# A change to a kernel

A Trainium2 kernel in raw Bass. Each change is traced through the code before it is run; then its result is given, and at the end why.

## The inputs

The reference program's inputs, by name, type and shape:

~~~text
x: float32 [4, 1024, 1024]
fside_BxSxS_0: float32 [4, 1024, 1024]
cond_512: float32 [4, 256]
L0_cond_w: float32 [1024]
L0_cond_u: float32 [1024]
L0_ffn_workspace: float32 [16, 1024]
L0_ffn_compete_w: float32 [16, 1024]
L0_ffn_compete_b: float32 [16]
L0_ffn_write_w: float32 [1024, 1024]
L0_ffn_write_b: float32 [1024]
L0_ffn_in_proj_w: float32 [3072, 1024]
L0_ffn_in_proj_b: float32 [3072]
L0_ffn_out_proj_w: float32 [1024, 1024]
L0_ffn_out_proj_b: float32 [1024]
L0_ffn_ig_w: float32 [1, 1024]
L0_ffn_ig_b: float32 [1]
L0_ffn_norm_pre_w: float32 [1024]
L0_ffn_norm_post_w: float32 [1024]
~~~

## The kernel

This version passes the check below. Parts that the changes do not touch are left out, as marked.

~~~python
import concourse.bass as bass
from concourse import mybir
from contextlib import ExitStack
fp32 = mybir.dt.float32
bf16 = mybir.dt.bfloat16
ALU = mybir.AluOpType
ACT = mybir.ActivationFunctionType
AXX = mybir.AxisListType.X
P = 128
B, T, C = 4, 1024, 1024
TD = 256
S, K = 16, 4
H = C // 64
NC = C // P
NT = B * NC
BS = B * S
HS = H * S
HP = H // 2
Q = 4
TQ = T // Q
EXP_CAP = 10686474581524.463
ER_CAP = 2.0 ** 62
BIG = 3.0e38
SCALE = 0.125
def wait(eng, sem, count):
    if not (isinstance(count, int) and count <= 0):
        eng.wait_ge(sem, count)
def exists(n):
    return not isinstance(n, int) or 0 <= n < NT
# ... lines 30 to 38 left out
def build(nc, xT, kT, x, cond, w_cols, u_cols, work_t, cw_cols, npre_cols, cb_col, wr_T, wr_b, wq, wk_T,
          wv_T, bq_cols, bk_cols, bv_cols, wo_T, wo_b, npost, out):
    with ExitStack() as ctx:
        def sb(name, shape, dt=fp32):
            return ctx.enter_context(nc.sbuf_tensor(name, shape, dt))
        def sem(name):
            return ctx.enter_context(nc.semaphore(name))
        x0T_d = nc.dram_tensor("x0T_scratch", [NT, P, T], fp32).ap()
        x1T_d = nc.dram_tensor("x1T_scratch", [NT, P, C], fp32).ap()
        A_d = nc.dram_tensor("A_scratch", [B, HP, P, NC * 32], fp32).ap()
        Bm_d = nc.dram_tensor("B_scratch", [B, 2, P, C], fp32).ap()
        sb_d = nc.dram_tensor("score_bias_scratch", [B, HP, 32], fp32).ap()
        xres = sb("xres", [P, NT, NC, P])
        ident = sb("ident", [P, P])
        cwz = sb("cwz", [P, NC, 32])
        cws = sb("cws", [P, 2, 32])
# ... lines 55 to 64 left out
        cbcol = sb("cbcol", [BS, 1])
        bqc = sb("bqc", [P, HP])
        bkc = sb("bkc", [P, HP])
        bvc = sb("bvc", [P, HP])
        nprec = sb("nprec", [P, NC])
        top8 = sb("top8", [BS, 24])
        hstat = sb("hstat", [P, 4])
        work = sb("work", [P, 18944])
        def cut(at, n):
            return work[:, at:at + n]
        banks = [ctx.enter_context(nc.psum_tensor(f"bank{i}", [P, 2 * 512], fp32)) for i in range(4)]
# ... lines 76 to 83 left out
        def csem(name):
            cond_sems.append(cond_ctx.enter_context(nc.semaphore(name)))
            return cond_sems[-1]
# ... lines 87 to 90 left out
        with nc.Block() as block:
            @block.sync
            def _(sp):
                sp.dma_start(kbuf[0], kT[0, :, :]).then_inc(k_in[0], 16)
                sp.dma_start(condb.rearrange("p (b d) -> p b d", b=B),
                             cond.rearrange("(o b) d -> o b d", o=1).broadcast_to([P, B, TD])).then_inc(cin, 16)
                for dst, src in ((wcol[:], w_cols), (ucol[:], u_cols), (cwraw, cw_cols), (nprec[:], npre_cols),
                                 (cbcol[:], cb_col), (bqc[:], bq_cols), (bkc[:], bk_cols), (bvc[:], bv_cols)):
                    sp.dma_start(dst, src).then_inc(cin, 16)
                sp.dma_start(rbuf[0], xT[0, :, :]).then_inc(r_in[0], 16)
                sp.dma_start(kbuf[1], kT[1, :, :]).then_inc(k_in[1], 16)
            @block.gpsimd
            def _(pool):
                nc.gpsimd.memset(ident[:], 0.0).then_inc(c_id, 1)
                nc.gpsimd.memset(fold[:], 0.0).then_inc(c_id, 1)
                nc.gpsimd.memset(ones_row, 1.0).then_inc(c_id, 1)
                pool.wait_ge(c_id, 3)
                nc.gpsimd.affine_select(out=ident[:], in_=ident[:], compare_op=ALU.not_equal, fill=1.0, base=0,
                                        pattern=[[-1, P]], channel_multiplier=1).then_inc(c_id, 1)
                for q in range(Q):
                    nc.gpsimd.affine_select(out=fold[:], in_=fold[:], compare_op=ALU.not_equal, fill=1.0,
                                            base=-32 * q, pattern=[[-1, S]], channel_multiplier=1).then_inc(c_id, 1)
                    pool.wait_ge(c_id, 5 + q)
            @block.vector
            def _(dve):
                n = [0]
                def step(ins):
                    n[0] += 1
                    ins.then_inc(c_dve, 1)
                    dve.wait_ge(c_dve, n[0])
                step(nc.vector.memset(tiny[:, 0:1], -1e-8))
                step(nc.vector.memset(tiny[:, 1:2], 1e-8))
                step(nc.vector.memset(tiny[:, 2:4], 1e-6))
                step(nc.vector.memset(cwz[:], 0.0))
                step(nc.vector.memset(sumsq_w[:], 0.0))
                step(nc.vector.memset(sumsq_w[:, S:S + 1], 1.0))
                step(nc.vector.memset(head0_row[0], 0.0))
                step(nc.vector.memset(head0_row[0].rearrange("o (b r) -> o b r", b=B)[:, :, 0:S], 1.0))
                step(nc.vector.memset(top8[:, 8:16], BIG))
                dve.wait_ge(cin, 9 * 16)
                step(nc.vector.tensor_reduce(small[:, 0:4], condb.rearrange("p (b d) -> p b d", b=B), AXX, ALU.add))
                step(nc.vector.tensor_tensor(cwz[:, :, 0:S], cwraw.rearrange("p (c s) -> p c s", c=NC),
                                             nprec[:].rearrange("p (c o) -> p c o", o=1).broadcast_to([P, NC, S]),
                                             ALU.mult))
                dve.wait_ge(c_act, 3)
                step(nc.vector.tensor_scalar(small[:, 8:12], small[:, 4:8], 1.0, None, ALU.add))
                step(nc.vector.reciprocal(small[:, 12:16], small[:, 8:12]))
                step(nc.vector.tensor_scalar(small[:, 16:20], small[:, 12:16], 0.5, 0.5, ALU.mult, ALU.add))
                step(nc.vector.tensor_scalar(small[:, 20:24], small[:, 12:16], 0.2, 0.8, ALU.mult, ALU.add))
                half = small[:, 16:20].rearrange("p (b o) -> p b o", o=1).broadcast_to([P, B, NC])
                g4 = small[:, 20:24].rearrange("p (b o) -> p b o", o=1).broadcast_to([P, B, NC])
                step(nc.vector.tensor_tensor(decay[:], wcol[:].rearrange("p (b c) -> p b c", b=B), half, ALU.mult))
                step(nc.vector.tensor_copy(gain[:], g4))
                step(nc.vector.memset(head0_row[1], 0.0))
                step(nc.vector.memset(head0_row[1].rearrange("o (b r) -> o b r", b=B)[:, :, 0:S], 1.0))
            @block.scalar
            def _(act):
                nc.scalar.preload_act_table_set("natural_log_exp_and_others")
                act.wait_ge(cin, 9 * 16)
                nc.scalar.activation(wcol[:], wcol[:], ACT.Exp).then_inc(c_act, 1)
                act.wait_ge(c_act, 1)
                nc.scalar.activation(wcol[:], wcol[:], ACT.Exp, scale=-1.0).then_inc(c_act, 1)
                act.wait_ge(c_dve, 10)
                nc.scalar.activation(small[:, 4:8], small[:, 0:4], ACT.Exp, scale=-1.0).then_inc(c_act, 1)
# ... lines 155 to 165 left out
        lgacc = cut(17408, B * TQ).rearrange("p (b t) -> p b t", b=B)
        ps_num = banks[0:2]
        ps_nat = banks[2]
        ps_lg = banks[3]
        x0_out = csem("x0_out")
        ek_raw, eu_raw, er_raw = csem("ek_raw"), csem("eu_raw"), csem("er_raw")
# ... lines 172 to 178 left out
        with nc.Block() as block:
            @block.sync
            def _(sp):
                def body(n, p):
                    if exists(n + 1) and not (isinstance(n, int) and n == 0):
                        wait(sp, dv_used, n)
                        sp.dma_start(kbuf[1 - p], kT[n + 1, :, :]).then_inc(k_in[1 - p], 16)
                    if exists(n) and not (isinstance(n, int) and n == 0):
                        wait(sp, s_ok, n - 1)
                        sp.dma_start(rbuf[p], xT[n, :, :]).then_inc(r_in[p], 16)
                    if exists(n - 2):
                        wait(sp, x0_ok, n - 1)
                        sp.dma_start(x0T_d[n - 2, :, :], x0T).then_inc(x0_out, 16)
                over_tiles(sp, body, 2)
                sp.wait_ge(x0_out, 16 * NT)
            @block.scalar
            def _(act):
                act.wait_ge(c_dve, 19)
                def exps(n, p):
                    wait(act, k_in[p], (n // 2 + 1) * 16)
                    wait(act, ek_ok, n)
                    nc.scalar.activation(ekr, kbuf[p], ACT.Exp).then_inc(ek_raw, 1)
                    wait(act, delta_ok, n)
                    nc.scalar.activation(eur, kbuf[p], ACT.Exp, bias=ucol[:, bass.ds(n, 1)]).then_inc(eu_raw, 1)
                nc.scalar.preload_act_table_set("natural_log_exp_and_others")
                exps(0, 0)
                def body(n, p):
                    if exists(n - 1):
                        wait(act, er_ok, n)
                        nc.scalar.activation(rbuf[1 - p], rbuf[1 - p], ACT.Ln, bias=1.0).then_inc(l1_ok, 1)
                        wait(act, den_ok, n)
                        d = den[1 - p]
                        nc.scalar.activation(d, d, ACT.Relu, bias=tiny[:, 0:1]).then_inc(guard_ok, 1)
                        wait(act, guard_ok, n)
                        nc.scalar.activation(d, d, ACT.Ln, bias=tiny[:, 1:2]).then_inc(l2_ok, 1)
                    if exists(n):
                        wait(act, r_in[p], (n // 2 + 1) * 16)
                        nc.scalar.activation(rbuf[p], rbuf[p], ACT.Exp, scale=-1.0).then_inc(er_raw, 1)
                    if exists(n - 2):
                        wait(act, x0_ok, n - 1)
                        wait(act, lg_ok, n - 2)
                        nc.scalar.activation(sq, x0T, ACT.Square).then_inc(sq_ok, 1)
                        nc.scalar.activation(cws[:, p, :], cwz[:, (n - 2) % NC, :], ACT.Copy).then_inc(cws_ok, 1)
                    if exists(n + 1):
                        exps(n + 1, 1 - p)
                    if exists(n - 1):
                        wait(act, s_ok, n)
                        nc.scalar.activation(den[1 - p], den[1 - p], ACT.Exp, scale=-1.0).then_inc(y_ok, 1)
                    if exists(n - 2):
                        wait(act, nat_ok, n - 1)
                        nc.scalar.activation(xres[:, n - 2, :, :].rearrange("p a c -> p (a c)"), ps_nat[:, :],
                                             ACT.Copy).then_inc(nat_ev, 1)
                over_tiles(act, body, 2)
            @block.vector
            def _(dve):
                nc.vector.memset(lgacc, 0.0).then_inc(lg_zero, 1)
                def body(n, p):
                    if exists(n):
                        wait(dve, ek_raw, n + 1)
                        wait(dve, df_ok, n)
                        nc.vector.tensor_scalar(ek, ekr, EXP_CAP, None, ALU.min).then_inc(ek_ok, 1)
                    if exists(n - 3):
                        wait(dve, lg_ok, n - 2)
                        if isinstance(n, int) and n == 3:
                            dve.wait_ge(lg_zero, 1)
                        wait(dve, lg_add, n - 3)
                        acc = lgacc[:, (n - 3) // NC, :]
                        nc.vector.tensor_tensor(acc, ps_lg[:, 0:TQ], acc, ALU.add).then_inc(lg_add, 1)
                    if exists(n):
                        wait(dve, ek_ok, n + 1)
                        wait(dve, nb_ok, n)
                        nc.vector.tensor_tensor(ekv, ek, kbuf[p], ALU.mult).then_inc(ekv_ok, 1)
                        wait(dve, eu_raw, n + 1)
                        wait(dve, den_ok, n - 1)
                        nc.vector.scalar_tensor_tensor(delta[p], eur, EXP_CAP, ek, ALU.min, ALU.subtract)\
                            .then_inc(delta_ok, 1)
                    if exists(n - 2):
                        wait(dve, y_ok, n - 1)
                        wait(dve, num_ok, n - 1)
                        wait(dve, x0_out, (n - 2) * 16)
                        wait(dve, lg_ok, n - 2)
                        wait(dve, nat_ok, n - 2)
                        g = gain[:].rearrange("p b c -> p (b c)")[:, bass.ds(n - 2, 1)]
                        nc.vector.scalar_tensor_tensor(x0T, ps_num[p][:, :], g, den[p], ALU.mult, ALU.mult)\
                            .then_inc(x0_ok, 1)
                    if exists(n):
                        dec = decay[:].rearrange("p b c -> p (b c)")[:, bass.ds(n, 1)].broadcast_to([P, T])
                        wait(dve, sum1_ok, n)
                        nc.vector.tensor_tensor_scan(db[:, ::-1], dec, ek[:, ::-1], 0.0, ALU.mult, ALU.add)\
                            .then_inc(db_ok, 1)
                        wait(dve, x0_ok, n - 1)
                        nc.vector.tensor_tensor_scan(den[p], dec, ek, 0.0, ALU.mult, ALU.add).then_inc(df_ok, 1)
                        wait(dve, ekv_ok, n + 1)
                        wait(dve, num_ok, n)
                        nc.vector.tensor_tensor_scan(nf, dec, ekv, 0.0, ALU.mult, ALU.add).then_inc(nf_ok, 1)
                        nc.vector.tensor_tensor_scan(nb[:, ::-1], dec, ekv[:, ::-1], 0.0, ALU.mult, ALU.add)\
                            .then_inc(nb_ok, 1)
                        wait(dve, er_raw, n + 1)
                        nc.vector.tensor_scalar(rbuf[p], rbuf[p], ER_CAP, None, ALU.min).then_inc(er_ok, 1)
                over_tiles(dve, body, 3)
            @block.gpsimd
            def _(pool):
                def body(n, p):
                    if exists(n):
                        wait(pool, delta_ok, n + 1)
                        nc.gpsimd.tensor_tensor(kbuf[p], delta[p], kbuf[p], ALU.mult).then_inc(dv_ok, 1)
                    if exists(n - 1):
                        wait(pool, l1_ok, n)
                        wait(pool, l2_ok, n)
                        nc.gpsimd.tensor_tensor(den[1 - p], den[1 - p], rbuf[1 - p], ALU.add).then_inc(s_ok, 1)
                    if exists(n):
                        wait(pool, df_ok, n + 1)
                        wait(pool, db_ok, n + 1)
                        nc.gpsimd.tensor_tensor(den[p], den[p], db, ALU.add).then_inc(sum1_ok, 1)
                        wait(pool, sum1_ok, n + 1)
                        nc.gpsimd.tensor_tensor(den[p], den[p], delta[p], ALU.add).then_inc(den_ok, 1)
                over_tiles(pool, body, 1)
            @block.tensor
            def _(pe):
                pe.wait_ge(c_id, 8)
                def body(n, p):
                    def numerator(v, have, used, k):
                        wait(pe, have, n + 1)
                        for h in range(2):
                            cols = slice(512 * h, 512 * h + 512)
                            last = nc.tensor.matmul(ps_num[p][:, cols], ident[:], v[:, cols], start=(k == 0),
                                                    stop=(k == 2), skip_group_check=True)
                        if used:
                            last.then_inc(used, 1)
                    if exists(n - 2):
                        wait(pe, x0_ok, n - 1)
                        wait(pe, nat_ev, n - 2)
                        for tc in range(NC):
                            last = nc.tensor.transpose(ps_nat[:, tc * P:(tc + 1) * P], x0T[:, tc * P:(tc + 1) * P],
                                                       ident[:])
                        last.then_inc(nat_ok, 1)
                    if exists(n):
                        numerator(kbuf[p], dv_ok, dv_used, 0)
                    if exists(n - 2):
                        wait(pe, sq_ok, n - 1)
                        wait(pe, cws_ok, n - 1)
                        wait(pe, lg_add, n - 2)
                        for k, (w, v) in enumerate(((cws[:, p, :], x0T), (sumsq_w[:], sq))):
                            for q in range(Q):
                                last = nc.tensor.matmul(ps_lg[32 * q:32 * q + 32, 0:TQ], w,
                                                        v[:, q * TQ:(q + 1) * TQ], start=(k == 0), stop=(k == 1))
                        last.then_inc(lg_ok, 1)
                    if exists(n):
                        numerator(nf, nf_ok, None, 1)
                        numerator(nb, nb_ok, num_ok, 2)
                over_tiles(pe, body, 2)
        CH = C // 2
        ring = [cut(at, 4096).rearrange("p (a c) -> p a c", a=4) for at in (0, 4096, 10240)]
        lgT, repl, ew = cut(10240, 1032), cut(11272, 1032), cut(12304, T)
        WTz = cut(8192, 1024).rearrange("p (t b s) -> p t b s", t=NC, b=B)
        Xb = cut(9216, C)
        XbT = cut(14336, NC * BS).rearrange("p (c s) -> p c s", c=NC)
        wbb, tsum = cut(14848, CH), cut(15360, CH)
        nat = [cut(14336, CH), cut(14848, CH)]
        kkz = cut(8192, 1024).rearrange("p (h b s) -> p h b s", h=HP, b=B)
        vvz = cut(9216, 1024).rearrange("p (h b s) -> p h b s", h=HP, b=B)
        stageA = [cut(14336 + 512 * i, 512) for i in range(4)]
        stageB = [cut(8192, 1024)[64 * i:64 * i + 64, :] for i in (0, 1)]
        Amat = cut(10240, 4096).rearrange("p (i h x) -> p i h x", i=2, h=HP)
        Bmat = [cut(at, 2048).rearrange("p (i x) -> p i x", i=2) for at in (14336, 0)]
        sbias = sb("sbias", [P, 2, HS])
        bias_in = [sem("score_bias_in_0"), sem("score_bias_in_1")]
        lognat = cut(16384, NC * BS).rearrange("p (t x) -> p t x", t=NC)
        wsT = cut(16384, NC * BS).rearrange("p (c x) -> p c x", c=NC)
        ws, npb = cut(16896, CH), cut(17920, C)
        brows = cut(17408, CH)
        sbrow, obrow = [brows[0:1, :], brows[32:33, :]], [brows[64:65, :], brows[96:97, :]]
        head_sems, tail_sems = {}, {}
        def stage_sem(held, name):
            if name not in held:
                held[name] = sem(name)
            return held[name]
        def load_bias(sp, t, b):
            wait(sp, bias_in[t], 16 * b)
            sp.dma_start(sbias[:, b % 2, :], sb_d[b:b + 1, :, :].rearrange("o h r -> o (h r)").broadcast_to([P, HS]))\
                .then_inc(bias_in[t], 16)
        xTb = [cut(2048 + 1024 * i, 1024).rearrange("p (c t) -> p c t", c=NC) for i in (0, 1)]
        xT_in = [[sem(f"xT_in_{t}_even"), sem(f"xT_in_{t}_odd")] for t in range(2)]
        def load_x(sp, t, b, tc, m, p):
            if t == 0:
                src = x0T_d[b * NC:(b + 1) * NC, :, bass.ds(tc * P, P)].rearrange("c p t -> p c t")
            else:
                src = x1T_d[m, :, :].rearrange("p (c t) -> p c t", c=NC)
            sp.dma_start(xTb[p], src).then_inc(xT_in[t][p], 16)
        def head(t):
            def hsem(name):
                return stage_sem(head_sems, f"head_{name}")
            c_in, st_s = hsem("rows_in"), hsem("bias_out")
            w_in = [hsem(f"weights_in_{i}") for i in range(3)]
            st_a = [hsem(f"A_out_{i}") for i in range(4)]
            st_b = [hsem("B_out_even"), hsem("B_out_odd")]
            if t == 0:
                lgt_ps, nat_rstd, nat_ln, lognat_ok = (
                    hsem(x) for x in ("lgt_ps", "nat_rstd", "nat_ln", "lognat_ok"))
            lgT_ps, lgT_ok, dtop, sel_ok, repl_ok = (hsem(x) for x in ("lgT_ps", "lgT_ok", "top", "sel", "repl"))
            e4_ok, e_ok, mask_ok, w_ok, wt_ps = (hsem(x) for x in ("e4", "e", "mask", "W", "WT_ps"))
            wtz0, wtz_ok, xb_ps, xb_a, xb_d = (hsem(x) for x in ("WTz0", "WTz", "Xb_ps", "Xb_act", "Xb_dve"))
            xbt_ps, xbt_ok, wr_ps, t1_ok, t2_ok = (hsem(x) for x in ("XbT_ps", "XbT", "write_ps", "t1", "t2"))
            ssq_ok, ln_ok, rs_ok, ws_ok, wst_ps = (hsem(x) for x in ("ssq", "ln", "rstd", "ws", "wsT_ps"))
            wsT_ok, kk_ps, kz, kk_ok, vv_ps, vv_ok = (hsem(x) for x in ("wsT", "kk_ps", "kkz0", "kk", "vv_ps", "vv"))
            ss_ps, kn_ok, vn_ok, kt_ps, vt_ps = (hsem(x) for x in ("ssq_ps", "kk_nat", "vv_nat", "kkT_ps", "vvT_ps"))
            prod_ps, ev_a, ev_d, sb_ps, sb_ok = (hsem(x) for x in ("prod_ps", "ev_act", "ev_dve", "sb_ps", "sb"))
            psA, psB, psX, ps3 = banks[0], banks[1], banks[3], banks[2]
            psC, psK = ps3[:, 0:512], ps3[:, 512:1024]
            psW, psT = psB[:, 0:512], psB[:, 512:1024]
            def prod(i):
                return banks[(0, 3)[i % 2] if i < HP else (0, 3, 1, 2)[i % 4]]
            def wait_product(eng, i, copies=3):
                if i >= 0:
                    eng.wait_ge(ev_d if i % 2 else ev_a,
                                2 * (i // 2 + 1) if i < HP else HP + 3 * ((i - HP) // 2) + copies)
            with nc.Block() as block:
                @block.sync
                def _(sp):
                    def piece(slot, w, i):
                        sp.dma_start(ring[slot], w[:, 4 * i:4 * i + 4, :]).then_inc(w_in[slot], 16)
                    piece(0, wr_T, 0)
                    piece(1, wr_T, 1)
                    if t == 0:
                        sp.wait_ge(lgt_ps, 1)
                        for h in range(2):
                            half = slice(CH * h, CH * h + CH)
                            sp.dma_start(obrow[h], wo_b[half].rearrange("(o c) -> o c", o=1)).then_inc(c_in, 16)
                            sp.dma_start(ws[64 * h:64 * h + 64, :], work_t[:, half]).then_inc(c_in, 16)
                        sp.dma_start(npb, npost.rearrange("(o c) -> o c", o=1).broadcast_to([P, C])).then_inc(c_in, 16)
                    for h in range(2):
                        sp.dma_start(wbb[64 * h:64 * h + 64, :], wr_b[CH * h:CH * h + CH]
                                     .rearrange("(o c) -> o c", o=1).broadcast_to([BS, CH])).then_inc(c_in, 16)
                    for slot, w, i, free, count in ((2, wk_T, 0, wt_ps, 1), (0, wk_T, 1, wr_ps, 1),
                                                    (1, wv_T, 0, wr_ps, 2), (2, wv_T, 1, kk_ps, 1),
                                                    (0, wq, 0, kk_ps, 2), (1, wq, 1, vv_ps, 1)):
                        sp.wait_ge(free, count)
                        piece(slot, w, i)
                    sp.wait_ge(sb_ok, 2)
                    for h in range(2):
                        sp.dma_start(sb_d[:, 4 * h:4 * h + 4, :].rearrange("(o b) h s -> o h b s", o=1),
                                     sbrow[h].rearrange("o (h b s) -> o h b s", h=4, b=B)).then_inc(st_s, 16)
                    for i in range(HP):
                        wait_product(sp, i)
                        sp.dma_start(A_d[2:B, i, :, :].rearrange("b p x -> p b x"),
                                     stageA[i % 4].rearrange("p (b x) -> p b x", b=2)).then_inc(st_a[i % 4], 16)
                        if i in (3, HP - 1):
                            piece(i // 4, wo_T, i // 4)
                    sp.wait_ge(st_s, 32)
                    load_bias(sp, t, 0)
                    for i in range(HP, 2 * HP):
                        k, r32 = (i - HP) // 4, (i - HP) % 4 * 32
                        wait_product(sp, i, 1)
                        for b in range(2, B):
                            sp.dma_start(Bm_d[b, k, r32:r32 + 32, :], stageB[i % 2][32 * b - 64:32 * b - 32, :])\
                                .then_inc(st_b[i % 2], 16)
                        if i == HP + 3:
                            load_bias(sp, t, 1)
                            for m in range(2):
                                load_x(sp, t, 0, m, m, m)
                    for i in range(4):
                        sp.wait_ge(st_a[i], 16 * 2)
                    sp.wait_ge(st_b[0], 16 * 8)
                    sp.wait_ge(st_b[1], 16 * 8)
                    sp.wait_ge(bias_in[t], 16 * 2)
                @block.tensor
                def _(pe):
                    if t == 0:
                        for i in range(2 * B):
                            last = nc.tensor.transpose(psA[:, i * P:(i + 1) * P],
                                                       lgacc[:, i // 2, (i % 2) * P:(i % 2 + 1) * P], ident[:])
                        last.then_inc(lgt_ps, 1)
                        pe.wait_ge(lognat_ok, B)
                    for c in range(NC):
                        last = nc.tensor.transpose(psB[0:BS, c * P:(c + 1) * P], lognat[:, c, :], ident[:])
                    last.then_inc(lgT_ps, 1)
                    pe.wait_ge(w_ok, 1)
                    for c in range(NC):
                        last = nc.tensor.transpose(psC[:, c * BS:(c + 1) * BS], ew[0:BS, c * P:(c + 1) * P],
                                                   ident[0:BS, 0:BS])
                    last.then_inc(wt_ps, 1)
                    pe.wait_ge(wtz_ok, 1)
                    for c in range(NC):
                        for h in range(2):
                            for b in range(B):
                                last = nc.tensor.matmul(
                                    psX[32 * b:32 * b + 32, 512 * h:512 * h + 512], WTz[:, c, b, :],
                                    xres[:, b * NC + 4 * h:b * NC + 4 * h + 4, c, :],
                                    start=(c == 0), stop=(c == NC - 1), skip_group_check=True)
                    last.then_inc(xb_ps, 1)
                    pe.wait_ge(xb_a, 1)
                    pe.wait_ge(xb_d, 1)
                    for c in range(NC):
                        last = nc.tensor.transpose(psA[:, c * P:(c + 1) * P], Xb[:, c * P:(c + 1) * P], ident[:])
                    last.then_inc(xbt_ps, 1)
                    pe.wait_ge(xbt_ok, 1)
                    def project(ps, xT, i, slot, done):
                        for c in range(4 * i, 4 * i + 4):
                            for q in range(Q):
                                last = nc.tensor.matmul(
                                    ps[32 * q:32 * q + 32, :], xT[:, c, 32 * (q % 2):32 * (q % 2) + 32],
                                    ring[slot][:, c % 4, CH * (q // 2):CH * (q // 2) + CH],
                                    start=(c == 0), stop=(c == NC - 1), skip_group_check=True)
                        last.then_inc(done, 1)
                    def unfold(ps, src, done):
                        for j in range(4):
                            last = nc.tensor.transpose(ps[:, j * P:(j + 1) * P], src[:, j * P:(j + 1) * P], ident[:])
                        last.then_inc(done, 1)
                    for i in range(2):
                        pe.wait_ge(w_in[i], 16)
                        project(psW, XbT, i, i, wr_ps)
                    pe.wait_ge(ssq_ok, 1)
                    for h in range(2):
                        for k in range(2):
                            last = nc.tensor.matmul(psT[64 * h:64 * h + 64, 0:1], ident[:, 64 * k:64 * k + 64],
                                                    hstat[:, 0:1], start=(k == 0), stop=(k == 1),
                                                    skip_group_check=True)
                    last.then_inc(ss_ps, 1)
                    pe.wait_ge(ws_ok, 2)
                    unfold(psC, ws, wst_ps)
                    pe.wait_ge(wsT_ok, 1)
                    for i, slot, loads in ((0, 2, 1), (1, 0, 2)):
                        pe.wait_ge(w_in[slot], 16 * loads)
                        project(psK, wsT, i, slot, kk_ps)
                    for i, slot in ((0, 1), (1, 2)):
                        pe.wait_ge(w_in[slot], 16 * 2)
                        project(psC, wsT, i, slot, vv_ps)
                        if i == 0:
                            pe.wait_ge(kn_ok, 1)
                            unfold(psT, nat[0], kt_ps)
                    pe.wait_ge(kk_ok, 4)
                    for hp in range(HP):
                        r0 = 32 * (hp // 4)
                        last = nc.tensor.matmul(psK[r0:r0 + 1, hp % 4 * P:(hp % 4 + 1) * P], bqc[:, hp:hp + 1],
                                                kkz[:, hp, :, :], start=True, stop=True)
                    last.then_inc(sb_ps, 1)
                    pe.wait_ge(vn_ok, 1)
                    unfold(psW, nat[1], vt_ps)
                    for i in range(2 * HP):
                        hp, slot = i % HP, i % HP // 4
                        ps = prod(i)
                        if i < HP + 2:
                            wait_product(pe, i - 2)
                        elif i >= HP + 4:
                            wait_product(pe, i - 4)
                        if i % 4 == 0:
                            pe.wait_ge(w_in[slot], 16 * (3 + i // HP))
                        if i < HP:
                            for c in range(NC):
                                last = nc.tensor.matmul(ps[:, c * P:(c + 1) * P],
                                                        ring[slot][:, hp % 4, c * P:(c + 1) * P], kkz[:, hp, :, :],
                                                        start=True, stop=True)
                        else:
                            pe.wait_ge(vv_ok, 4)
                            for h in range(2):
                                cols = slice(512 * h, 512 * h + 512)
                                last = nc.tensor.matmul(ps[:, cols], vvz[:, hp, :, :], ring[slot][:, hp % 4, cols],
                                                        start=True, stop=(hp > 0))
                                if hp == 0:
                                    last = nc.tensor.matmul(ps[:, cols], head0_row[h], obrow[h],
                                                            start=False, stop=True)
                        last.then_inc(prod_ps, 1)
                def copy_product(eng, copy, i):
                    eng.wait_ge(prod_ps, i + 1)
                    done, ps = ev_d if i % 2 else ev_a, prod(i)
                    if i < HP:
                        new = ps[:, :].rearrange("p (c b r) -> p b c r", c=NC, b=B)
                        copy(Amat[:, :, i, :].rearrange("p b (c r) -> p b c r", c=NC), new[:, 0:2, :, :])\
                            .then_inc(done, 1)
                        wait(eng, st_a[i % 4], 16 * (i // 4))
                        copy(stageA[i % 4].rearrange("p (b c r) -> p b c r", b=2, c=NC), new[:, 2:B, :, :])\
                            .then_inc(done, 1)
                    else:
                        k, r32 = (i - HP) // 4, (i - HP) % 4 * 32
                        wait(eng, st_b[i % 2], 32 * ((i - HP) // 2))
                        copy(stageB[i % 2], ps[64:P, :]).then_inc(done, 1)
                        if i < HP + 2:
                            for j in range(4):
                                eng.wait_ge(st_a[j], 16 * 2)
                        for b in range(2):
                            copy(Bmat[k][r32:r32 + 32, b, :], ps[32 * b:32 * b + 32, :]).then_inc(done, 1)
                @block.gpsimd
                def _(pool):
                    for s in cond_sems if t == 0 else tail_sems.values():
                        pool.sem_clear(s)
                @block.scalar
                def _(act):
                    nc.scalar.preload_act_table_set("natural_log_exp_and_others")
                    if t == 0:
                        act.wait_ge(lgt_ps, 1)
                        ss = psA[:, :].rearrange("p (g q r) -> p g q r", g=2 * B, q=Q)[:, :, :, S]
                        sm = small[:].rearrange("p (g q) -> p g q", g=2 * B)
                        nc.scalar.activation(sm, ss, ACT.Ln, bias=tiny[:, 2:3], scale=1.0 / C).then_inc(nat_ln, 1)
                        act.wait_ge(nat_ln, 1)
                        nc.scalar.activation(small[:], small[:], ACT.Exp, scale=-0.5).then_inc(nat_rstd, 1)
                    act.wait_ge(lgT_ps, 1)
                    nc.scalar.activation(lgT[0:BS, 0:T], psB[0:BS, :], ACT.Identity, bias=cbcol[:]).then_inc(lgT_ok, 1)
                    act.wait_ge(sel_ok, 2)
                    nc.scalar.activation(top8[:, 16:20], top8[:, 0:4], ACT.Exp, bias=top8[:, 20:21],
                                         accum_out=top8[:, 21:22]).then_inc(e4_ok, 1)
                    nc.scalar.activation(ew[0:BS, :], lgT[0:BS, 0:T], ACT.Exp, bias=top8[:, 20:21]).then_inc(e_ok, 1)
                    act.wait_ge(xb_ps, 1)
                    nc.scalar.activation(Xb[:, 0:512], psX[:, 0:512], ACT.Copy).then_inc(xb_a, 1)
                    act.wait_ge(t2_ok, 1)
                    nc.scalar.activation(nat[0], tsum, ACT.Square, accum_out=hstat[:, 0:1]).then_inc(ssq_ok, 1)
                    act.wait_ge(ss_ps, 1)
                    nc.scalar.activation(hstat[:, 1:2], psT[:, 0:1], ACT.Ln, bias=tiny[:, 2:3], scale=1.0 / C)\
                        .then_inc(ln_ok, 1)
                    act.wait_ge(ln_ok, 1)
                    nc.scalar.activation(hstat[:, 2:3], hstat[:, 1:2], ACT.Exp, scale=-0.5).then_inc(rs_ok, 1)
                    act.wait_ge(kk_ps, 2)
                    nc.scalar.activation(nat[0], psK, ACT.Copy).then_inc(kn_ok, 1)
                    act.wait_ge(vv_ps, 2)
                    nc.scalar.activation(nat[1], psC, ACT.Copy).then_inc(vn_ok, 1)
                    for i in range(0, 16, 2):
                        copy_product(act, lambda o, x: nc.scalar.activation(o, x, ACT.Copy), i)
                @block.vector
                def _(dve):
                    nc.vector.memset(WTz, 0.0).then_inc(wtz0, 1)
                    nc.vector.memset(lgT[0:BS, T:T + 4], BIG).then_inc(wtz0, 1)
                    if t == 0:
                        dve.wait_ge(nat_rstd, 1)
                        for b in range(B):
                            src = psA[:, b * 256:(b + 1) * 256].rearrange("p (h q r) -> p h q r", h=2, q=Q)
                            rst = small[:, b * 8:(b + 1) * 8].rearrange("p (h q o) -> p h q o", h=2, o=1)
                            dst = lognat[:, :, b * S:(b + 1) * S].rearrange("p (q h) s -> p h q s", h=2)
                            nc.vector.tensor_tensor(dst, src[:, :, :, 0:S], rst.broadcast_to([P, 2, Q, S]),
                                                    ALU.mult).then_inc(lognat_ok, 1)
                    dve.wait_ge(lgT_ok, 1)
                    nc.vector.max(top8[:, 0:8], lgT[0:BS, 0:T]).then_inc(dtop, 1)
                    dve.wait_ge(dtop, 1)
                    nc.vector.tensor_copy(top8[:, 8:12], top8[:, 0:4]).then_inc(sel_ok, 1)
                    nc.vector.tensor_scalar(top8[:, 20:21], top8[:, 0:1], -1.0, None, ALU.mult).then_inc(sel_ok, 1)
                    dve.wait_ge(sel_ok, 1)
                    dve.wait_ge(wtz0, 2)
                    nc.vector.match_replace(repl[0:BS, 0:T + 4], top8[:, 8:16], lgT[0:BS, 0:T + 4], -BIG)\
                        .then_inc(repl_ok, 1)
                    dve.wait_ge(repl_ok, 1)
                    nc.vector.tensor_tensor(repl[0:BS, 0:T], repl[0:BS, 0:T], lgT[0:BS, 0:T], ALU.not_equal)\
                        .then_inc(mask_ok, 1)
                    dve.wait_ge(e4_ok, 1)
                    nc.vector.reciprocal(top8[:, 22:23], top8[:, 21:22]).then_inc(mask_ok, 1)
                    dve.wait_ge(mask_ok, 2)
                    dve.wait_ge(e_ok, 1)
                    nc.vector.scalar_tensor_tensor(ew[0:BS, :], repl[0:BS, 0:T], top8[:, 22:23], ew[0:BS, :],
                                                   ALU.mult, ALU.mult).then_inc(w_ok, 1)
                    dve.wait_ge(wt_ps, 1)
                    nc.vector.tensor_copy(WTz[:, :, :, 0:S], psC.rearrange("p (t b s) -> p t b s", t=NC, b=B))\
                        .then_inc(wtz_ok, 1)
                    dve.wait_ge(c_in, 16 * (7 if t == 0 else 2))
                    nc.vector.tensor_tensor(wbb, wbb, ws, ALU.add).then_inc(t1_ok, 1)
                    dve.wait_ge(xb_ps, 1)
                    nc.vector.tensor_copy(Xb[:, 512:1024], psX[:, 512:1024]).then_inc(xb_d, 1)
                    dve.wait_ge(xbt_ps, 1)
                    nc.vector.tensor_copy(XbT.rearrange("p c (b s) -> p c b s", b=B),
                                          psA[:, :].rearrange("p (c b r) -> p c b r", c=NC, b=B)[:, :, :, 0:S])\
                        .then_inc(xbt_ok, 1)
                    nc.vector.memset(cut(8192, 2048), 0.0).then_inc(kz, 1)
                    dve.wait_ge(wr_ps, 2)
                    dve.wait_ge(t1_ok, 1)
                    nc.vector.tensor_tensor(tsum, psW, wbb, ALU.add).then_inc(t2_ok, 1)
                    dve.wait_ge(rs_ok, 1)
                    for h in range(2):
                        rows = slice(64 * h, 64 * h + 64)
                        nc.vector.scalar_tensor_tensor(ws[rows, :], tsum[rows, :], hstat[rows, 2:3],
                                                       npb[rows, CH * h:CH * h + CH], ALU.mult, ALU.mult)\
                            .then_inc(ws_ok, 1)
                    dve.wait_ge(wst_ps, 1)
                    nc.vector.tensor_copy(wsT.rearrange("p (h j) x -> p j h x", h=2),
                                          psC.rearrange("p (j h x) -> p j h x", j=4, h=2)).then_inc(wsT_ok, 1)
                    dve.wait_ge(kz, 1)
                    for ps, z, bias, have, done in ((psT, kkz, bkc, kt_ps, kk_ok), (psW, vvz, bvc, vt_ps, vv_ok)):
                        dve.wait_ge(have, 1)
                        for h in range(2):
                            for e in range(2):
                                rows = slice(64 * e, 64 * e + 64)
                                nc.vector.tensor_tensor(
                                    z[rows, 4 * h:4 * h + 4, :, S * e:S * e + S],
                                    ps[rows, :].rearrange("p (j g b s) -> p j g b s", j=4, g=2, b=B)[:, :, h, :, :],
                                    bias[rows, 4 * h:4 * h + 4].rearrange("p (h o i) -> p h o i", o=1, i=1)
                                    .broadcast_to([64, 4, B, S]), ALU.add).then_inc(done, 1)
                        if z is kkz:
                            dve.wait_ge(sb_ps, 1)
                            for h in range(2):
                                nc.vector.tensor_copy(sbrow[h], psK[32 * h:32 * h + 1, :]).then_inc(sb_ok, 1)
                    for i in range(1, 16, 2):
                        copy_product(dve, nc.vector.tensor_copy, i)
        x1s = [cut(4096 + 1024 * i, 1024) for i in (0, 1)]
        y = cut(6144, C)
        sc = [cut(7168 + 256 * i, 256) for i in (0, 1)]
        att, attT = cut(7680, 256), cut(7936, 256)
        x1T, lp = cut(8192, C), cut(9216, P)
        xo = [cut(8192, C), cut(9216, C)]
# ... lines 672 to 674 left out
        def tail(t):
            first = t == 0
            junk = junks[t]
            def tsem(name):
                return stage_sem(tail_sems, f"tail_{name}")
# ... lines 680 to 690 left out
            else:
                fin = tsem("final")
            ps_s = [banks[0][:, 0:256], banks[0][:, 512:768]]
            ps_at, ps_l = banks[1][:, 0:256], banks[1][:, 512:640]
            ps_l2 = banks[1][:, 640:656]
            ps_o, ps_x = banks[2], banks[3]
            with nc.Block() as block:
                @block.sync
                def _(sp):
                    def store(m, p):
                        if first:
                            wait(sp, x1_ok, m + 1)
                            sp.dma_start(xres[:, bass.ds(m // NC * NC, NC), m % NC, :],
                                         x1s[p].rearrange("p (c x) -> p c x", c=NC)).then_inc(x1_out[p], 16)
                            wait(sp, xt_ev, m + 1)
# ... lines 706 to 751 left out
                    if first:
                        sp.wait_ge(x1T_out, 16 * NT)
                @block.tensor
                def _(pe):
                    def scores(m, p, part):
                        i = m // NC % 2
                        if part == 0:
                            wait(pe, bias_in[t], (m // NC + 1) * 16)
                            wait(pe, xT_in[t][p], (m // 2 + 1) * 16)
                            wait(pe, bias_ok, m - 1)
                        for c in range(4 * part, 4 * part + 4):
                            last = nc.tensor.matmul(ps_s[p], xTb[p][:, c, :], Amat[:, i, :, c * 32:c * 32 + 32],
                                                    start=(c == 0), stop=(c == NC - 1))
                        if part == 1:
                            last.then_inc(sc_ps, 1)
                    def body(m, p):
                        if exists(m + 1):
                            scores(m + 1, 1 - p, 0)
                        if exists(m):
                            wait(pe, att_ok, m + 1)
                            wait(pe, at_ev, m)
                            for k in range(2):
                                last = nc.tensor.transpose(ps_at[:, k * P:(k + 1) * P], att[:, k * P:(k + 1) * P],
                                                           ident[:])
                            last.then_inc(at_ps, 1)
                        if exists(m + 1):
                            scores(m + 1, 1 - p, 1)
                        if exists(m):
                            i = m // NC % 2
                            wait(pe, at_ev, m + 1)
                            wait(pe, y_ok, m)
                            for k in range(2):
                                for h in range(2):
                                    cols = slice(512 * h, 512 * h + 512)
                                    last = nc.tensor.matmul(ps_o[:, cols], attT[:, k * P:(k + 1) * P],
                                                            Bmat[k][:, i, cols], start=(k == 0), stop=(k == 1),
                                                            skip_group_check=True)
                            last.then_inc(o_ps, 1)
                        if first and exists(m - 2):
                            wait(pe, xt_ev, m - 1)
                            wait(pe, l_ok, m - 2)
                            for c in range(NC):
                                q = c % Q
                                last = nc.tensor.matmul(ps_l[32 * q:32 * q + 32, :], cwz[:, c, :],
                                                        x1T[:, c * P:(c + 1) * P], start=(c < Q), stop=(c >= Q),
                                                        skip_group_check=True)
                            last.then_inc(l_ps, 1)
                        if first and exists(m - 1):
                            wait(pe, x1_ok, m)
                            for c in range(NC):
                                last = nc.tensor.transpose(ps_x[:, c * P:(c + 1) * P],
                                                           x1s[1 - p][:, c * P:(c + 1) * P], ident[:])
                            last.then_inc(xt_ps, 1)
                        if first and exists(m - 2):
                            wait(pe, lp_ok, m - 1)
                            nc.tensor.matmul(ps_l2, lp, fold[:], start=True, stop=True).then_inc(l2_ps, 1)
                    scores(0, 0, 0)
                    scores(0, 0, 1)
                    over_tiles(pe, body, 2 if first else 0)
                @block.vector
                def _(dve):
# ... lines 813 to 824 left out
                    def body(m, p):
# ... lines 826 to 843 left out
                        if exists(m - 1):
# ... lines 845 to 847 left out
                            nc.vector.tensor_tensor(y.rearrange("p (c x) -> p c x", c=NC),
                                                    ps_o[:, :].rearrange("p (c x) -> p c x", c=NC),
                                                    xres[:, bass.ds(n // NC * NC, NC), n % NC, :],
                                                    ALU.add).then_inc(y_ok, 1)
                        if exists(m + 1):
# ... lines 853 to 864 left out
                def _(act):
                    nc.scalar.preload_act_table_set("natural_log_exp_and_others")
                    def expo(m, p):
                        wait(act, sub_ok, m + 1)
                        nc.scalar.activation(sc[p], sc[p], ACT.Exp, scale=SCALE).then_inc(e_ok, 1)
                    def body(m, p):
                        if exists(m):
                            wait(act, at_ps, m + 1)
                            wait(act, o_ps, m)
                            nc.scalar.activation(attT, ps_at, ACT.Copy).then_inc(at_ev, 1)
                        if exists(m - 1):
                            wait(act, y_ok, m)
                            nc.scalar.activation(junk, y, ACT.Square, accum_out=stat[:, 0:1]).then_inc(ssq_ok, 1)
                            wait(act, ssq_ok, m)
                            nc.scalar.activation(stat[:, 1:2], stat[:, 0:1], ACT.Ln, bias=tiny[:, 2:3],
                                                 scale=1.0 / C).then_inc(ln_ok, 1)
                            wait(act, ln_ok, m)
                            nc.scalar.activation(stat[:, 2:3], stat[:, 1:2], ACT.Exp, scale=-0.5).then_inc(rs_ok, 1)
                        if exists(m + 1):
                            expo(m + 1, 1 - p)
                        if first and exists(m - 2):
                            wait(act, l_ps, m - 1)
                            nc.scalar.activation(lp, ps_l, ACT.Copy).then_inc(lp_ok, 1)
                        if first and exists(m - 1):
                            q = stat2[1 - p]
                            wait(act, x1_ok, m)
                            wait(act, l_ok, m - 2)
                            nc.scalar.activation(junk, x1s[1 - p], ACT.Square, accum_out=q[:, 0:1])\
                                .then_inc(ssq2_ok, 1)
                            wait(act, ssq2_ok, m)
                            nc.scalar.activation(q[:, 1:2], q[:, 0:1], ACT.Ln, bias=tiny[:, 2:3],
                                                 scale=1.0 / C).then_inc(ln2_ok, 1)
                            wait(act, ln2_ok, m)
                            nc.scalar.activation(q[:, 2:3], q[:, 1:2], ACT.Exp, scale=-0.5).then_inc(rs2_ok, 1)
                            wait(act, xt_ps, m)
                            wait(act, l_ps, m - 1)
                            wait(act, x1T_out, (m - 1) * 16)
                            nc.scalar.activation(x1T, ps_x[:, :], ACT.Copy).then_inc(xt_ev, 1)
                    expo(0, 0)
                    over_tiles(act, body, 2 if first else 1)
                if first:
                    @block.gpsimd
                    def _(pool):
                        for s in head_sems.values():
                            pool.sem_clear(s)
                else:
                    @block.gpsimd
                    def _(pool):
                        def body(m, p):
                            wait(pool, x1_ok, m + 1)
                            wait(pool, xo_in[p], (m // 2 + 1) * 16)
                            nc.gpsimd.tensor_tensor(x1s[p], x1s[p], xo[p], ALU.add).then_inc(fin, 1)
                        over_tiles(pool, body, 0)
# ... lines 918 to 923 left out
def kernel(**inputs):
# ... lines 925 to 928 left out
    def cols(v, rep=1):
        return np.tile(v.reshape(-1, P).T, (1, rep))
    def chunked(w):
        return w.reshape(-1, P, w.shape[1]).transpose(1, 0, 2)
    ipw, ipb = i["L0_ffn_in_proj_w"], i["L0_ffn_in_proj_b"]
    arrays = {
# ... lines 935 to 940 left out
        "workspace": np.tile(i["L0_ffn_workspace"], (B, 1)),
        "cw_cols": chunked(i["L0_ffn_compete_w"].T).reshape(P, NC * S),
        "npre_cols": cols(i["L0_ffn_norm_pre_w"]),
        "cb_col": np.tile(i["L0_ffn_compete_b"], B).reshape(BS, 1),
# ... lines 945 to 951 left out
        "bv_cols": cols(ipb[2 * C:]),
        "wo_T": chunked(i["L0_ffn_out_proj_w"].T),
        "wo_b": i["L0_ffn_out_proj_b"],
        "npost": i["L0_ffn_norm_post_w"],
# ... lines 956 to 958 left out
    for name, a in arrays.items():
        a = np.ascontiguousarray(a)
        fed[f"in_{name}"] = a
        args.append(nc.dram_tensor(f"in_{name}", a.shape, mybir.dt.from_np(a.dtype), kind="ExternalInput").ap())
    args.append(nc.dram_tensor("out_0", [NT, P, C], fp32, kind="ExternalOutput").ap())
# ... lines 964 to 967 left out
~~~

## The check

Each version is built for the chip and then run in the instruction-level simulator with its race detector on. The run must end, and the outputs must be finite and agree with the reference within bounds. A version can fail by a data race, a semaphore race, a deadlock, NaN or inf, wrong values, a read of memory that it has not written, or a refusal by the build. The simulator fills memory that was never written with NaN and refuses most reads of bytes that still belong to an earlier tile.

## Change 1, to the kernel above

~~~diff
--- before.py
+++ after.py
@@ -370,6 +370,7 @@
                 return stage_sem(head_sems, f"head_{name}")
             c_in, st_s = hsem("rows_in"), hsem("bias_out")
             w_in = [hsem(f"weights_in_{i}") for i in range(3)]
+            wo_in = [hsem(f"wo_in_{i}") for i in range(4)]
             st_a = [hsem(f"A_out_{i}") for i in range(4)]
             st_b = [hsem("B_out_even"), hsem("B_out_odd")]
             if t == 0:
@@ -392,6 +393,9 @@
                 if i >= 0:
                     eng.wait_ge(ev_d if i % 2 else ev_a,
                                 2 * (i // 2 + 1) if i < HP else HP + 3 * ((i - HP) // 2) + copies)
+            def keep_warm(ps, n):
+                for _ in range(n):
+                    nc.tensor.matmul(ps[:, 0:512], ident[:], xres[:, 0, 0:4, :], start=True, stop=True)
             with nc.Block() as block:
                 @block.sync
                 def _(sp):
@@ -422,8 +426,9 @@
                         wait_product(sp, i)
                         sp.dma_start(A_d[2:B, i, :, :].rearrange("b p x -> p b x"),
                                      stageA[i % 4].rearrange("p (b x) -> p b x", b=2)).then_inc(st_a[i % 4], 16)
-                        if i in (3, HP - 1):
-                            piece(i // 4, wo_T, i // 4)
+                        if i % 2:
+                            sp.dma_start(ring[i // 4][:, i % 4 - 1:i % 4 + 1, :], wo_T[:, i - 1:i + 1, :])\
+                                .then_inc(wo_in[i // 2], 16)
                     sp.wait_ge(st_s, 32)
                     load_bias(sp, t, 0)
                     for i in range(HP, 2 * HP):
@@ -452,6 +457,7 @@
                     for c in range(NC):
                         last = nc.tensor.transpose(psB[0:BS, c * P:(c + 1) * P], lognat[:, c, :], ident[:])
                     last.then_inc(lgT_ps, 1)
+                    keep_warm(psX, 5)
                     pe.wait_ge(w_ok, 1)
                     for c in range(NC):
                         last = nc.tensor.transpose(psC[:, c * BS:(c + 1) * BS], ew[0:BS, c * P:(c + 1) * P],
@@ -487,6 +493,7 @@
                     for i in range(2):
                         pe.wait_ge(w_in[i], 16)
                         project(psW, XbT, i, i, wr_ps)
+                    keep_warm(psX, 1)
                     pe.wait_ge(ssq_ok, 1)
                     for h in range(2):
                         for k in range(2):
@@ -494,6 +501,7 @@
                                                     hstat[:, 0:1], start=(k == 0), stop=(k == 1),
                                                     skip_group_check=True)
                     last.then_inc(ss_ps, 1)
+                    keep_warm(psX, 1)
                     pe.wait_ge(ws_ok, 2)
                     unfold(psC, ws, wst_ps)
                     pe.wait_ge(wsT_ok, 1)
@@ -521,15 +529,17 @@
                             wait_product(pe, i - 2)
                         elif i >= HP + 4:
                             wait_product(pe, i - 4)
-                        if i % 4 == 0:
-                            pe.wait_ge(w_in[slot], 16 * (3 + i // HP))
                         if i < HP:
+                            if i % 4 == 0:
+                                pe.wait_ge(w_in[slot], 16 * 3)
                             for c in range(NC):
                                 last = nc.tensor.matmul(ps[:, c * P:(c + 1) * P],
                                                         ring[slot][:, hp % 4, c * P:(c + 1) * P], kkz[:, hp, :, :],
                                                         start=True, stop=True)
                         else:
                             pe.wait_ge(vv_ok, 4)
+                            if i % 2 == 0:
+                                pe.wait_ge(wo_in[hp // 2], 16)
                             for h in range(2):
                                 cols = slice(512 * h, 512 * h + 512)
                                 last = nc.tensor.matmul(ps[:, cols], vvz[:, hp, :, :], ring[slot][:, hp % 4, cols],
@@ -538,6 +548,7 @@
                                     last = nc.tensor.matmul(ps[:, cols], head0_row[h], obrow[h],
                                                             start=False, stop=True)
                         last.then_inc(prod_ps, 1)
+                    keep_warm(banks[1], 3)
                 def copy_product(eng, copy, i):
                     eng.wait_ge(prod_ps, i + 1)
                     done, ps = ev_d if i % 2 else ev_a, prod(i)
~~~

### Trace

1. The diff, hunk by hunk.
- Four semaphores `wo_in[0..3]` join `head_sems`.
- `keep_warm(ps, n)` issues n fp32 matmuls, `ident` by `xres[:, 0, 0:4, :]`, into `ps[:, 0:512]`, with no wait and no increment.
- The two wo_T pieces on sync become four half pieces into `ring[i // 4][:, i % 4 - 1:i % 4 + 1, :]`, each on `wo_in[i // 2]`.
- `keep_warm(psX, 5)` follows the lgT transposes; psX is `banks[3]`.
- `keep_warm(psX, 1)` follows the write projection, and another follows the `ss_ps` matmuls.
- In the product loop the `w_in` wait is kept for i < HP only, and `wo_in[hp // 2]` is awaited for even i >= HP.
- `keep_warm(banks[1], 3)` stands after the product loop, outside it.

2. Are the new semaphores well formed? In one head, i = 1, 3, 5, 7 increment `wo_in[0]`, `[1]`, `[2]`, `[3]` once each by 16. TensorE waits for 16 at i = 8, 10, 12, 14, that is hp // 2 = 0, 1, 2, 3. There is one DMA per semaphore, so 16 means that all its data landed. For the second head, `for s in head_sems.values(): pool.sem_clear(s)` in the tail of t = 0 includes the new names, because `stage_sem` stores them there. All four DMAs are awaited by TensorE in the same block. The chip has 256 semaphores; the printed head names come to about 70 and the other printed groups are of tens, so four more are not a visible problem.

3. Do the half pieces overwrite weights still being read? At i = 1 the DMA writes `ring[0][:, 0:2]`, which held wq for products 0 and 1. The loop has executed `wait_product(sp, 0)` (ev_a >= 2) and `wait_product(sp, 1)` (ev_d >= 2). Those copies come after `prod_ps` 1 and 2, so both products have finished reading. At i = 3 it writes 2:4 after products 2 and 3; at i = 5 and 7 it writes `ring[1]` chunks 0:2 and 2:4 after products 4 to 7. The sources are `wo_T[:, 0:2]`, `2:4`, `4:6`, `6:8`. Product 8 reads `ring[0][:, 0]`, product 11 `ring[0][:, 3]`, product 15 `ring[1][:, 3]`. Source and destination agree.

4. Do the remaining `w_in` waits still count right? `ring[0]` receives wr_T 0, wk_T 1 and wq 0, which is 48; `ring[1]` receives wr_T 1, wv_T 0 and wq 1, also 48. The waits at i = 0 and i = 4 ask for `16 * 3`. The former fourth load of each is now on `wo_in`, and no printed line asks for 64. Closed.

5. Does a region sharing `ring[0]` become exposed? `Bmat[1]` lies at work columns 0 to 2047, the first two chunks of `ring[0]`. It is written by the copies of products 12 to 15. Those wait for `prod_ps` >= 13, behind products 8 to 11 on TensorE, where matmuls complete in program order. The wo_T DMAs into those chunks were awaited at i = 8. `load_x` writes columns 2048 to 4095 only after product 11's copy. Order is kept.

6. Is `keep_warm` legal? The stationary operand is 128 by 128, the moving operand is [128, 4, 128], which is 512 columns, and the output is 512 fp32 columns, one 2 KiB hardware bank. `ident` was awaited through `c_id`, and `xres[:, 0, ...]` was written for tile 0 in the time-mix block. In the second head it holds what the first tail stored there; the final wait on that store is in a left-out part of `store`'s block, and the passing `psX` matmuls read all of `xres` in the same head.

7. Can the first psX warm-up hit a reader? At block start, `banks[3]` was `ps_lg` or `ps_x`, whose readers are in the earlier block. In this block the first readers of psX are the `Xb` copies, gated by `xb_ps`, which comes later in TensorE order. The real projection then starts with `start=(c == 0)` and overwrites. Nothing is left of the warm-up result.

8. Can the second and third psX warm-ups hit a reader? TensorE has executed `pe.wait_ge(xb_a, 1)` and `pe.wait_ge(xb_d, 1)`, so both `Xb` reads of psX are over. The next user is product 1, since `prod(1)` is `banks[3]`, later on TensorE. Each `banks` entry has its own two hardware banks, so ScalarE's read of psT in `banks[1]` does not collide. Closed.

9. Can the last warm-up, `keep_warm(banks[1], 3)`, hit a reader? For i >= HP, `prod(i)` is `banks[(0, 3, 1, 2)[i % 4]]`. Products 8 to 15 use banks 0, 3, 1, 2, 0, 3, 1, 2. Product 14 (14 % 4 = 2) is therefore in `banks[1]`, and product 15 in `banks[2]`.

10. What does TensorE wait for between product 14 and the warm-up? At i = 14, `wait_product(pe, 10)` and `wo_in[3]`. At i = 15, `wait_product(pe, 11)` only, since 15 is odd for `wo_in`; `vv_ok` is long met. After `last.then_inc(prod_ps, 1)` for i = 15 comes the warm-up with no wait. The latest `ev_a` count required is for product 10: 8 + 3 * 1 + 3 = 14. Product 14's copies take `ev_a` from 17 to 20, and no TensorE line waits for these.

11. Who reads product 14? ScalarE, because `range(0, 16, 2)` includes 14. After `prod_ps >= 15` it copies `ps[64:P, :]` to `stageB[0]`, having waited on `st_b[0]` for 32 * 3 = 96, and then `ps[0:32, :]` and `ps[32:64, :]` to `Bmat[1]`. All three read all 1024 columns, including 0 to 511, on the partitions that the warm-up writes.

12. Could time separate them in practice? Between product 14 and the warm-up TensorE has only product 15, two 512-column matmuls. ScalarE has three 1024-column copies, near 1 µs each by the Trainium skill's ScalarE page, plus the `st_b` wait on a DMA. An overlap is very likely, and no semaphore orders the pair anyway. The Trainium skill's PSUM page says that TensorE writing a bank × quadrant while ScalarE reads it is a collision that the hardware does not arbitrate.

13. Weighing. The half pieces and the psX warm-ups are ordered by steps 3 to 8. The tail warm-up overwrites `banks[1]` columns 0 to 511 while product 14 is still to be copied, unordered on every schedule. Wrong `Bmat` and `Bm_d` contents would only follow from it. The forecast is a data race in PSUM, met in the first head between the warm-up matmul and ScalarE's copies of product 14.

Verdict before the run: it fails with a data race (chance of passing: 3 in 100).

### Result

The version failed with a data race.

~~~text
PsumBankConflict: PSUM bank conflict (core 0): Activation READ(bank1) and the earlier PE WRITE(bank1) both use PSUM bank 2, partitions 64-95, and nothing orders them: the earlier instruction is PE instruction #1012 and engine Activation is only synchronized with PE instructions through #1007.
Prior Instruction I-1559 :  PE Matmult out=[dt.float32@bank1_set:[[1024, 128], [1, 512]]] in=[dt.float32@xres_set:[[32768, 128], [1, 512]], dt.float32@ident_set:[[128, 128], [1, 128]]] start_tensor_calc=True stop_tensor_calc=True tile_size=(128, 128) tile_position=(0, 0) 
Current Instruction I-1654 : ACT Activation wait:S[head_B_out_even]>=96 out=[dt.float32@work_set+8192:[[18944, 64], [1, 1024]]] in=[dt.float32@bank1_set+65536:[[1024, 64], [1, 1024]], 0, 1, 0] func=ActivationFunctionType.Copy  update:S[head_ev_act]++1
~~~

## Trying a fix

Steps 10 and 11 found it. PE #1012 is the third `keep_warm(banks[1], 3)` matmul, and #1007 ends product 14. ScalarE's `ps[64:P, :]` copy, waiting for `head_B_out_even` >= 96, reads hardware bank 2. `banks[0]` after product 12's copies frees soonest.

~~~diff
--- before.py
+++ after.py
@@ -549,5 +549,6 @@
                                                             start=False, stop=True)
                         last.then_inc(prod_ps, 1)
-                    keep_warm(banks[1], 3)
+                    wait_product(pe, 12)
+                    keep_warm(banks[0], 3)
                 def copy_product(eng, copy, i):
                     eng.wait_ge(prod_ps, i + 1)
~~~

`wait_product(pe, 12)` asks `ev_a` for 8 + 3 * 2 + 3 = 17, product 12's last copy. Products 13 to 15 lie in `banks[3]`, `[1]` and `[2]`, so `banks[0]` has no reader left. No copy waits for the warm-up, so no cycle arises, and the tail's scores overwrite `banks[0]` later on TensorE. The remaining risk is a hidden fault in the second head, or one that rests on left-out lines; it looks small. Chance of passing: 93 in 100.

The patched version passed the check.

The pass confirms that the 17 counts of `ev_a` order the moved warm-up behind product 12's last copy; it does not show whether PE #1012 is the third warm-up matmul, and the patched version was not run on a chip. The patch cures the fault. It gives up the overlap of the warm-up with product 12's copies. Keeping `banks[1]` behind `wait_product(pe, 14)` would also order it, with a later start.

## Why change 1 failed

The rule comes from the Trainium skill's PSUM page: a TensorE write and a ScalarE read of one PSUM bank and quadrant need an order between them, which the hardware does not supply.

Before the change, `wait_product(pe, i - 4)` stood ahead of each reuse of a bank in the last products, and no TensorE line of the block wrote `banks[1]` after product 14.

A chip would be harmed: the page describes a status 1004 collision with wrong read data, and the warm-up also overwrites values that `Bmat[1]` and `stageB[0]` still need.

The trace in hindsight. The forecast before the first run was right, by the right cause. Steps 9 to 11 decided it, and they hold.

Step 2 is false where it says the printed head names "come to about 70": they come to 60 with the four new ones. Its 256 semaphores are those of one NeuronCore, not of the chip. The conclusion there does not depend on either. The other recounted numbers hold, among them 48, 14, and 17 to 20.

Step 6 rested partly on a left-out part of `store`'s block. The patched version keeps the other added lines and passes, which settles that doubt for the check.

To carry over. When dummy matmuls are added after a loop that rotates PSUM banks, work out which product last held the chosen bank and which wait covers its final copy. Waits inside the loop that lag by four products do not cover the last ones.
